# A change to a kernel

A Trainium2 kernel in raw Bass. Each change is traced through the code before it is run; then its result is given, and at the end why.

## The inputs

From the reference program:

~~~python
kernel_name = 'mk_audio_tower_d2_tok_audfeat512_r4_019aff'
~~~

The reference program's inputs, by name, type and shape:

~~~text
x: float32 [32, 500, 64]
L0_tok_weight: float32 [128, 192]
L0_tok_bias: float32 [1, 128]
L0_attn_theta_log: float32 [256]
L0_attn_nu_log: float32 [256]
L0_attn_gamma_log: float32 [256]
L0_attn_B_re: float32 [256, 128]
L0_attn_B_im: float32 [256, 128]
L0_attn_C_re: float32 [128, 256]
L0_attn_C_im: float32 [128, 256]
L0_attn_D: float32 [128, 128]
L0_ffn_gate_weight: float32 [16, 128]
L0_ffn_w1: float32 [16, 512, 128]
L0_ffn_w2: float32 [16, 128, 512]
L1_attn_Wq: float32 [128, 128]
L1_attn_Wk: float32 [128, 128]
L1_attn_Wv: float32 [128, 128]
L1_attn_Wo: float32 [128, 128]
L1_attn_idx_sample: int32 [38]
L1_ffn_w1: float32 [64, 128, 256]
L1_ffn_b1: float32 [64, 256]
L1_ffn_w2: float32 [64, 256, 128]
L1_ffn_b2: float32 [64, 128]
L1_ffn_router_w: float32 [128, 64]
L1_ffn_router_b: float32 [64]
~~~

## The kernel

This version passes the check below. Parts that the changes do not touch are left out, as marked.

~~~python
from contextlib import ExitStack
import concourse.bass as bass
from concourse import mybir
ALU = mybir.AluOpType
ACT = mybir.ActivationFunctionType
X = mybir.AxisListType.X
F32 = mybir.dt.float32
F16 = mybir.dt.float16
BF16 = mybir.dt.bfloat16
I32 = mybir.dt.int32
U32 = mybir.dt.uint32
B, L, D = 32, 166, 128
# ... lines 13 to 21 left out
E0, FF0 = 16, 512
FC = FF0 // 128
E1, FF1, TOP1 = 64, 256, 42
HC = FF1 // 128
NH, DH = 8, 16
# ... lines 27 to 29 left out
GE, NG = 16, 4
TW, CW = 128, 384
NTW, NCW = 42, 14
# ... lines 33 to 41 left out
CUT = -2.5e38
WARM = 8
# ... lines 44 to 50 left out
PI2_C = 6.283185307179586 - 6.28125 - 0.0019350051879882812
def chunk(c):
    return bass.ts(c, CH)
class Kernel:
# ... lines 55 to 63 stand in the diff
GC = GB * LC
TIMES = LC + STEP - 1
TABLE_ANGLE = 60
class RecurrenceTables:
    def __init__(self, nc, k, ctx):
        def sb(name, shape, dt=F32):
            return ctx.enter_context(nc.sbuf_tensor(f"lru_{name}", shape, dt))
# ... lines 71 to 75 left out
        self.ex = sb("ex", [128, 7, 4])
# ... lines 77 to 84 left out
        self.work = sb("work", [128, 2, STEP, 128])
# ... lines 86 to 101 left out
        self.done = k.semaphore("lru_tables_ready")
# ... lines 103 to 105 left out
    def sync_weights(self, sp):
        for dst, name in ((self.w_cr[:, 0], "c_re"), (self.w_cr[:, 1], "c_im"), (self.w_b[:, 0, :], "b_re"),
                          (self.w_b[:, 1, :], "b_im"), (self.w_d[:], "d")):
            sp.dma_start(dst, self.k.a[name]).then_inc(self.weights_in, 16)
# ... lines 110 to 115 left out
    def pool_diagonals(self, pool, ident):
        pool.wait_ge(self.factors_made, 1)
        shape = [128, 2 * STEP, 128]
        for m in range(2):
            factor = self.factor[:, m, :, 0:STEP]
            for p in range(2):
                self.nc.gpsimd.tensor_tensor(self.on_diag[:, m, p], ident.unsqueeze(1).broadcast_to([128, STEP, 128]),
                                             factor[:, p].unsqueeze(2).broadcast_to([128, STEP, 128]), ALU.mult).then_inc(self.diag_made, 1)
# ... lines 124 to 130 left out
    def act_turned_inputs(self, act):
        act.wait_ge(self.gammas, 1)
        act.wait_ge(self.b_product, 1)
        for p in range(2):
            turned = self.k.bank[:, 7, 2 * p * 128:(2 * p + 2) * 128]
            self.nc.scalar.activation(self.b_turned[:, p, 0:2].rearrange("p q d -> p (q d)"), turned, ACT.Copy,
                                      scale=self.par[:, 2, p:p + 1]).then_inc(self.done, 1)
            self.nc.scalar.activation(self.b_turned[:, p, 2], turned[:, 128:], ACT.Copy, scale=self.gamma[:, p:p + 1]).then_inc(self.done, 1)
    def act_sines(self, act):
        act.wait_ge(self.step, TABLE_ANGLE)
        self.nc.scalar.activation(self.ang[:, 1], self.ang[:, 0], ACT.Sin).then_inc(self.sine, 1)
        self.nc.scalar.activation(self.ang[:, 2], self.ang[:, 0], ACT.Sin, scale=0.5).then_inc(self.sine, 1)
    def dve_tables(self, dve, made, count):
        par, ex, bits, mag, ph = self.par, self.ex, self.bits, self.mag, self.ph
# ... lines 145 to 151 left out
        def exponential(out, x, cols):
# ... lines 153 to 159 left out
            src, dst = w[4], w[5]
            for c in (1.0 / 720, 1.0 / 120, 1.0 / 24, 1.0 / 6, 0.5, 1.0):
                step(v.scalar_tensor_tensor(dst, src, c, w[3], ALU.add, ALU.mult))
                src, dst = dst, src
# ... lines 164 to 196 left out
        dve.wait_ge(made, count)
# ... lines 198 to 203 left out
        for m, turn in enumerate((ang[:, 2], ang[:, 1])):
# ... lines 205 to 207 left out
    def dve_out_tables(self, dve):
        v, work, w_out, w_cr, factor = self.nc.vector, self.work, self.w_out, self.w_cr, self.factor
        n = [0]
        for p in range(2):
# ... lines 212 to 215 left out
            for q, (x, y) in enumerate(((f_re, f_im), (f_neg, f_re))):
# ... lines 217 to 219 left out
                v.tensor_tensor(work[:, 1], c_im, y, ALU.mult).then_inc(self.out_made, 1)
                dve.wait_ge(self.out_made, n[0] + 1)
                v.tensor_tensor(w_out[:, 1:, p, q], work[:, 0], work[:, 1], ALU.subtract).then_inc(self.out_made, 1)
                n[0] += 2
def constants_and_tokens(nc, k, x, w_tok, bias, tables):
    with ExitStack() as ctx:
# ... lines 226 to 239 left out
        def _(sp):
# ... lines 241 to 249 left out
        def _(pool):
# ... lines 251 to 254 left out
            g.memset(k.sel[:], 0.0).then_inc(blank, 1)
            g.memset(k.hm[:], 1.0).then_inc(blank, 1)
            g.memset(k.mean_w[:], 1.0 / D).then_inc(made, 1)
            g.memset(k.ones[:], 1.0).then_inc(made, 1)
# ... lines 259 to 275 left out
        def _(pe):
# ... lines 277 to 291 left out
        def _(dve):
            tables.dve_tables(dve, made, MADE)
        @block.scalar
        def _(act):
# ... lines 296 to 304 left out
def norm_statistics(nc, k, name, table, pieces=None, width=CH, tile=HALF, count=NC):
    tiles = count * (width // tile)
    with ExitStack() as ctx:
# ... lines 308 to 317 left out
        if pieces:
            @block.sync
            def _(sp):
                k.expert_weights.sync_pieces(sp, *pieces)
            @block.gpsimd
            def _(pool):
                k.expert_weights.pool_pieces(pool, *pieces)
        def span(c):
            return bass.ts(c, width)
        def chunks(eng, work, ahead=1):
# ... lines 328 to 334 left out
        def _(pe):
# ... lines 336 to 339 left out
            def work(c, j):
# ... lines 341 to 351 left out
        def _(dve):
# ... lines 353 to 371 left out
        def _(act):
# ... lines 373 to 380 left out
def recurrence(nc, k, tables):
    a = k.a
    with ExitStack() as ctx:
        def sb(name, shape, dt=F32):
            return ctx.enter_context(nc.sbuf_tensor(f"lru_{name}", shape, dt))
        def sem(name):
            return k.semaphore(f"lru_{name}")
# ... lines 388 to 391 left out
        UB = 3
        diag = sb("diag", [128, 2, 4, HALF])
        ut = sb("ut", [128, UB, STEP, GC])
# ... lines 395 to 418 left out
        y_ready = sem("y_ready")
# ... lines 420 to 428 left out
        def _(sp):
# ... lines 430 to 438 left out
        def _(pool):
# ... lines 440 to 452 left out
        def _(act):
            sc = nc.scalar
# ... lines 455 to 457 left out
            def widen(n):
# ... lines 459 to 463 left out
                sc.activation(wide[:, j], wst[:, j, :], ACT.Copy, scale=1.0 / SHARE).then_inc(w_wide, 1)
            act.wait_ge(lag_product, 1)
            sc.activation(lags[:].rearrange("p j d -> p (j d)"), k.bank[:, 6, :], ACT.Copy).then_inc(lag_ready, 1)
# ... lines 467 to 469 left out
        def _(dve):
# ... lines 471 to 476 left out
            def normed(c):
                g, at = c // PERG, c % PERG * 2
                if g >= UB:
                    dve.wait_ge(y_ready, STEP * (g - UB + 1))
# ... lines 481 to 488 left out
            def state_part(g, p):
# ... lines 490 to 498 left out
                v.tensor_tensor(va[:, 1], va[:, 1], vb[:, 0], ALU.subtract).then_inc(joined, 1)
# ... lines 500 to 510 left out
                if g >= 2:
                    dve.wait_ge(y_ready, STEP * (g - 1))
# ... lines 513 to 515 left out
            def add(g, i):
                n = STEP * g + i
                steps = LC if i < L % STEP else LC - 1
                dve.wait_ge(y_ready, n + 1)
# ... lines 520 to 528 left out
            v.memset(ut[:], 0.0).then_inc(blank, 1)
# ... lines 530 to 558 left out
        def _(pe):
# ... lines 560 to 591 left out
            def output(g, i):
# ... lines 593 to 604 left out
                last.then_inc(y_ready, 1)
# ... lines 606 to 630 left out
class Normed:
    def __init__(self, nc, k, ctx, name, width=CH, tile=HALF):
# ... lines 633 to 635 left out
        self.ut = ctx.enter_context(nc.sbuf_tensor(f"{name}_ut", [128, 2, width], F32))
# ... lines 637 to 639 left out
    def pool_diagonal(self, pool, c, j):
        k, shape = self.k, [128, self.tiles, self.tile]
        pool.wait_ge(self.spread, c + 1)
        self.nc.gpsimd.tensor_tensor(
            self.diag[:, j], k.ident[:, 0:self.tile].unsqueeze(1).broadcast_to(shape),
            k.rstd[:, bass.ts(c, self.tiles)].unsqueeze(2).broadcast_to(shape), ALU.mult).then_inc(self.diag_ready, 1)
# ... lines 646 to 649 left out
    def dve_start(self, dve):
        dve.sem_inc(self.spread, 2)
# ... lines 652 to 655 left out
def first_mixture(nc, k):
    a = k.a
    with ExitStack() as ctx:
        def sb(name, shape, dt=F32):
            return ctx.enter_context(nc.sbuf_tensor(f"m0_{name}", shape, dt))
        def sem(name):
            return k.semaphore(f"m0_{name}")
# ... lines 663 to 668 left out
        scale = sb("scale", [128, NTW])
        u_tok = sb("u_tok", [128, NTW, 2, 128], F16)
        rows = sb("rows", [128, NTW, E0 + 8])
# ... lines 672 to 677 left out
        before = sb("before", [128, 128], F16)
# ... lines 679 to 689 left out
        past = sb("past", [128, NST, E0 - 1])
        owner = sb("owner", [128, NST])
        owner_i = sb("owner_i", [1, NST], I32)
        owned = sb("owned", [NST, 2, E0])
# ... lines 694 to 703 stand in the diff
        first = sem("token_first")
        second = sem("token_second")
        s = sem("routing_step")
        expd = sem("exp_ready")
# ... lines 708 to 710 left out
        shared = sem("weights_ready")
# ... lines 712 to 723 left out
        y_ready = sem("y_ready")
        y_kept = sem("y_kept")
# ... lines 726 to 731 left out
        def span(c):
            return slice(c * CW, (c + 1) * CW)
# ... lines 734 to 740 left out
        def _(sp):
# ... lines 742 to 749 left out
        @block.gpsimd
        def _(pool):
            g = nc.gpsimd
            g.memset(before[:], 1.0).then_inc(made, 1)
# ... lines 754 to 759 stand in the diff
            g.memset(going[:, :, 0:1], 0.0).then_inc(made, 1)
            g.affine_select(out=before[:], in_=before[:], compare_op=ALU.is_ge, fill=0.0, base=-1,
                            pattern=[[1, 128]], channel_multiplier=-1).then_inc(made, 1)
            pool.wait_ge(k.zeroed, 16)
            pool.wait_ge(second, NCW)
            pool.wait_ge(slots, 1)
            for n in range(NTW):
                rows_n = min(TW, T - n * TW)
# ... lines 768 to 771 left out
        def _(act):
            sc = nc.scalar
            sc.activation(gi[:, 0:128], k.ident[:], ACT.Copy).then_inc(gate_in, 1)
            sc.activation(scale[:], k.rstd[:, 0:NTW], ACT.Copy, scale=1.0 - SHARE).then_inc(scaled, 1)
            act.wait_ge(scaled, 1)
            for b in range(NCW):
# ... lines 778 to 783 left out
            sc.activation(gap[:], gap[:], ACT.Exp).then_inc(expd, 1)
            for c in range(NCW):
# ... lines 786 to 788 left out
                sc.activation(rt[:, span(c)], k.bank[0:E0, c % 4, 0:CW], ACT.Copy).then_inc(rt_ready, 1)
            load_table(nc, k, 1, ACT.Silu)
            for j in range(PARTS * NST):
                act.wait_ge(up, j + 1)
                sc.activation(set_banks(j), set_banks(j), ACT.Silu).then_inc(silu, 1)
        @block.vector
        def _(dve):
            v = nc.vector
            n = [0]
            def link(ins):
                n[0] += 1
                ins.then_inc(s, 1)
                dve.wait_ge(s, n[0])
# ... lines 802 to 814 left out
            dve.wait_ge(second, NCW)
# ... lines 816 to 818 left out
            v.tensor_tensor(gap[:], rows[:, :, 0:E0], wide(top[:, :, 0]), ALU.subtract).then_inc(s, 1)
# ... lines 820 to 828 left out
            v.memset(mask[T - (NTW - 1) * TW:, :, NTW - 1:], 0.0).then_inc(counted, 1)
# ... lines 830 to 838 left out
            count, whole, ends, start = few[:, 0], few[:, 1], few[:, 2], few[:, 3]
# ... lines 840 to 857 left out
            v.tensor_tensor(wt[:], gap[:], wide(tot[:, 1]), ALU.mult).then_inc(shared, 1)
            for i in range(late.count // 2):
                late.dve_piece(dve, i)
            link(v.tensor_tensor(past[:], line[:].unsqueeze(2).broadcast_to([128, NST, E0 - 1]),
                                 ends[:, 0:E0 - 1].unsqueeze(1).broadcast_to([128, NST, E0 - 1]), ALU.is_ge))
            link(v.tensor_reduce(owner[:], past[:], X, ALU.add))
            v.tensor_copy(owner_i[:], owner[0:1]).then_inc(owners, 1)
            v.tensor_scalar(count, upto[:, :, NTW - 1], 1.0, None, ALU.max)
            v.tensor_scalar(owned[:, 0], ends[0:NST], tile_no[0:NST, 0:1], None, ALU.is_gt)
# ... lines 867 to 870 left out
            link(v.reciprocal(few[:, 4], count))
            link(v.tensor_tensor(owned[:, 0], owned[:, 0], few[0:NST, 4], ALU.mult))
            for i in range(late.count // 2, late.count):
                late.dve_piece(dve, i)
            for j in range(PARTS * NST):
                dve.wait_ge(silu, j + 1)
                v.tensor_reduce(part[:, j // PARTS, j % PARTS * FP:(j % PARTS + 1) * FP], set_banks(j), X, ALU.add).then_inc(summed, 1)
            dve.wait_ge(parts_turned, 1)
# ... lines 879 to 886 stand in the diff
        @block.tensor
        def _(pe):
            t = nc.tensor
            warm_up(nc, k)
            pe.wait_ge(gate_in, 17)
            for b in range(NCW):
                if b >= 4:
                    pe.wait_ge(second, b - 3)
                for q in range(3):
                    m = 3 * b + q
                    last = t.matmul(token_banks(b)[:, q], k.hc[:, m * TW:(m + 1) * TW], gi[:], start=True, stop=True)
# ... lines 898 to 904 left out
            pe.wait_ge(shared, 1)
            for c in range(NCW):
# ... lines 907 to 911 left out
            pe.wait_ge(rt_ready, NCW)
# ... lines 913 to 939 left out
                                    start=(x == 0 and f == 0), stop=(x == E0 - 1 and f == FC - 1))
            last.then_inc(y_ready, 1)
            pe.wait_ge(y_kept, 1)
# ... lines 943 to 949 stand in the diff
            return ctx.enter_context(nc.sbuf_tensor(f"ch_{name}", shape, dt))
        self.nc, self.k = nc, k
        self.cand = sb("cand", [128, L + 8])
        self.best = sb("best", [128, 8])
        self.chosen = sb("chosen", [128, L])
        self.count = sb("count", [128, L])
# ... lines 956 to 961 left out
        self.kept = k.semaphore("ch_counts_kept")
        self.n = 0
    def link(self, dve, ins):
        self.n += 1
        ins.then_inc(self.step, 1)
        dve.wait_ge(self.step, self.n)
# ... lines 968 to 984 left out
    def dve_number(self, dve, g):
# ... lines 986 to 991 left out
        v.tensor_tensor(self.count[:], self.count[:], self.chosen[:], ALU.mult).then_inc(self.counted, 1)
        dve.wait_ge(self.counted, g + 1)
        v.tensor_copy(self.rank[:, g], self.count[:]).then_inc(self.kept, 1)
# ... lines 995 to 1000 left out
    def dve_keep(self, dve, g, cols):
        dve.wait_ge(self.turned, g + 1)
        self.nc.vector.tensor_copy(self.rank_t[:, :, g * 128:(g + 1) * 128],
                                   self.k.bank[0:HALF, 6, cols:cols + 256].rearrange("p (a b) -> p a b", a=2)).then_inc(self.kept, 1)
def sparse_attention(nc, k):
    a = k.a
    with ExitStack() as ctx:
        def sb(name, shape, dt=F32):
            return ctx.enter_context(nc.sbuf_tensor(f"at_{name}", shape, dt))
        def sem(name):
            return k.semaphore(f"at_{name}")
# ... lines 1012 to 1027 left out
        with ExitStack() as first:
            def sb1(name, shape, dt=F32):
                return first.enter_context(nc.sbuf_tensor(f"at_{name}", shape, dt))
            norm = Normed(nc, k, first, "at")
            ut = norm.ut
# ... lines 1033 to 1071 left out
            def _(sp):
# ... lines 1073 to 1075 left out
                sp.dma_start(idx[:], a["idx"].partition_broadcast(HALF)).then_inc(small_in, 16)
                k.expert_weights.sync_pieces(sp, *PIECES_SAMPLE)
            @block.gpsimd
            def _(pool):
# ... lines 1080 to 1105 left out
            def _(act):
                def work(c, j):
# ... lines 1108 to 1110 left out
                    nc.scalar.activation(qt[:, j], k.bank[:, 2, 0:CH], ACT.Copy).then_inc(q_copied, 1)
                    act.wait_ge(kt_ready, c + 1)
                    nc.scalar.activation(kt_all[:, chunk(c)], k.bank[:, 3, 0:CH], ACT.Copy).then_inc(kt_copied, 1)
# ... lines 1114 to 1126 left out
            def _(dve):
                v = nc.vector
                n = [0]
                def link(ins):
                    n[0] += 1
                    ins.then_inc(step, 1)
                    dve.wait_ge(step, n[0])
# ... lines 1134 to 1142 left out
                def work(c, j):
                    for b in range(2):
# ... lines 1145 to 1147 left out
                        v.tensor_tensor(ksm[:, b], k.bank[:, 6, b * 64:b * 64 + NS + 1].unsqueeze(1).broadcast_to([128, NH, NS + 1]),
                                        k.hm[:].unsqueeze(2).broadcast_to([128, NH, NS + 1]), ALU.mult).then_inc(ks_masked, 1)
# ... lines 1150 to 1153 left out
                    for q in range(4):
# ... lines 1155 to 1157 left out
                        sc = score_bank(j, q).rearrange("p (h s) -> p h s", h=NH)
                        dve.wait_ge(sc_ready, m + 1)
                        v.tensor_reduce(peak[:, q % 2], sc[:, :, 0:NS], X, ALU.max).then_inc(peaked, 1)
                        dve.wait_ge(peaked, m + 1)
                        v.tensor_tensor(m_all[:, q % 2, bass.ds((2 * c + q // 2) * NH, NH)], peak[:, q % 2],
                                        sc[:, :, NS:NS + 1].rearrange("p a b -> p (a b)"), ALU.subtract).then_inc(measured, 1)
# ... lines 1164 to 1188 left out
            def _(pe):
# ... lines 1190 to 1219 left out
                def work(c, j):
# ... lines 1221 to 1263 left out
def attend(nc, k, q_all, kt_all, v_all, v_mean, w_o, hmu, choice, expand, uline, urow, hmt):
    with ExitStack() as ctx:
        def sb(name, shape, dt=F32):
            return ctx.enter_context(nc.sbuf_tensor(f"att_{name}", shape, dt))
        def sem(name):
            return k.semaphore(f"att_{name}")
# ... lines 1270 to 1284 left out
        rows = sem("rank_rows")
# ... lines 1286 to 1312 left out
        def _(act):
# ... lines 1314 to 1351 left out
        def _(dve):
# ... lines 1353 to 1434 left out
        def _(pe):
            t = nc.tensor
            def rank_rows(b, gb, at):
# ... lines 1438 to 1442 left out
                last.then_inc(rows, 1)
# ... lines 1444 to 1461 left out
            def turn(b, x):
                if not exists(b):
                    return
                pe.wait_ge(normed, 2 * b + 2)
                if exists(b - 1):
                    pe.wait_ge(pt_ready, b)
                for half in range(2):
                    for g in range(2):
                        q = half * 2 + g
                        last = t.transpose(k.bank[0:HALF, 3, q * GR:(q + 1) * GR], prob[:, x % 2, g, half * HALF:(half + 1) * HALF],
                                           k.ident[0:GR, 0:GR])
                last.then_inc(turned, 1)
# ... lines 1474 to 1523 left out
            pe.wait_ge(choice.kept, 3)
# ... lines 1525 to 1534 left out
PIECES = 4
PIECE = GE * HC * 128 // PIECES
GROUP = 2 * PIECES
PIECES_N3, PIECES_SAMPLE, PIECES_SENDING = (0, 3), (3, 2 * GROUP), (2 * GROUP, NG * GROUP)
class ExpertWeights:
    def __init__(self, nc, k, ctx):
        def sb(name, shape, dt=F32):
            return ctx.enter_context(nc.sbuf_tensor(f"ew_{name}", shape, dt))
# ... lines 1543 to 1556 left out
    def sync_load(self, sp, n):
        src = self.k.a["e_w1"] if n % GROUP < PIECES else self.k.a["e_w2"]
# ... lines 1559 to 1561 left out
        sp.dma_start(self.raw[:, n % 2, :], src[:, first:first + PIECE]).then_inc(self.raw_in[n % 2], 16)
    def sync_keep(self, sp, n):
# ... lines 1564 to 1567 left out
        sp.dma_start(self.k.kept[n // GROUP - 1, :, 2 * mat:2 * mat + 2, cols], self.made[:, n % 2]).then_inc(self.k.kept_out[n % 2], 16)
# ... lines 1569 to 1577 left out
    def pool_pieces(self, pool, first, end):
        g = self.nc.gpsimd
        for n in range(first, end):
# ... lines 1581 to 1588 left out
            g.tensor_tensor(left, raw, out[:, 0], ALU.subtract).then_inc(self.raw_read, 1)
# ... lines 1590 to 1593 left out
class LateWeights:
    def __init__(self, nc, k, ctx):
        def sb(name, shape, dt=F32):
            return ctx.enter_context(nc.sbuf_tensor(f"lw_{name}", shape, dt))
# ... lines 1598 to 1607 left out
        self.count = self.end - self.first
    def sync_pieces(self, sp):
        def load(i):
# ... lines 1611 to 1613 left out
            src = self.k.a["e_w1"] if n % GROUP < PIECES else self.k.a["e_w2"]
# ... lines 1615 to 1617 left out
            sp.dma_start(self.raw[:, i % 2, :], src[:, first:first + PIECE]).then_inc(self.raw_in[i % 2], 16)
        load(0)
        load(1)
        for i in range(self.count):
# ... lines 1622 to 1625 left out
            sp.dma_start(self.k.kept[n // GROUP - 1, :, 2 * mat:2 * mat + 2, cols], self.made[:, i % 2]).then_inc(self.kept_out[i % 2], 16)
    def sync_kept(self, sp):
        for p in range(2):
            sp.wait_ge(self.kept_out[p], 16 * self.count // 2)
    def act_piece(self, act, i):
# ... lines 1631 to 1636 left out
        self.nc.scalar.activation(self.made[:, j, 0], self.raw[:, j], ACT.Copy).then_inc(self.rounded, 1)
        if i >= 2:
            act.wait_ge(self.split, i - 1)
        self.nc.scalar.activation(self.wide[:, j], self.raw[:, j], ACT.Copy, scale=1.0 / SHARE).then_inc(self.widened, 1)
# ... lines 1641 to 1646 left out
def second_mixture(nc, k, out):
    a = k.a
    with ExitStack() as ctx:
        def sb(name, shape, dt=F32):
            return ctx.enter_context(nc.sbuf_tensor(f"m1_{name}", shape, dt))
        def sem(name):
            return k.semaphore(f"m1_{name}")
        drop = E1 - TOP1
        HW = WB // 2
        PT = 2 * CW // TW
        NP = NCW // 2
        TB = WB // TW
        PARTS_Y = ((0, 4), (4, TB))
        KEEP = 4
        TURN_AT = 5
# ... lines 1662 to 1668 stand in the diff
        u_second = sb("u_second", [128, TP], F16)
# ... lines 1670 to 1675 stand in the diff
        comb = sb("comb", [E1, 2, 2 * CW])
        acc = k.hc
        hidden = sb("hidden", [128, 2, WB])
        h0 = sb("h0", [128, KEEP, 2, WB], F16)
# ... lines 1680 to 1683 left out
        u_low = sem("u_low")
        logits = sem("logits")
        copied = sem("logits_copied")
        s = sem("routing_step")
        least = sem("least_found")
# ... lines 1689 to 1694 stand in the diff
        comb_ready = sem("comb_ready")
        bias_ready = sem("bias_product")
        acc_ready = sem("acc_ready")
        up = [sem(f"up{c}") for c in range(HC)]
        gelu = [sem(f"gelu{c}") for c in range(HC)]
        first_of = [sem(f"hidden_first{c}") for c in range(HC)]
        second_of = [sem(f"hidden_second{c}") for c in range(HC)]
        passed_pool = sem("pool_passed")
        y_ready = [sem(f"y_ready{q}") for q in range(2)]
# ... lines 1704 to 1713 left out
        def span(c):
            return slice(c * CW, (c + 1) * CW)
        def banks0(x):
            return k.bank[:, 2 * (x % 2):2 * (x % 2) + 2, 0:HW]
        banks1 = k.bank[:, 4:6, 0:HW]
# ... lines 1719 to 1725 stand in the diff
                if grp >= 2:
                    sp.wait_ge(y_ready[1], (grp - 1) * NWB * GE + KEEP)
                for m in range(4):
                    sp.dma_start(k.weights[:, grp % 2, m], k.kept[grp - 1, :, m]).then_inc(group_in, 16)
# ... lines 1730 to 1739 left out
        def _(pool):
            g = nc.gpsimd
            g.memset(row[:, :, :, E1:E1 + 8], SENT).then_inc(filled, 1)
            for c in range(2):
                norm.pool_diagonal(pool, c, c)
            def u_lows(c):
                pool.wait_ge(u_high, c + 1)
                g.tensor_tensor(u_second[:, span(c)], ut[:, c % 2], u_first[:, span(c)], ALU.subtract).then_inc(u_low, 1)
            def ahead(c):
                if c >= NCW:
                    return
# ... lines 1751 to 1764 stand in the diff
                    pool.wait_ge(gelu[1], it + 1)
                    pool.wait_ge(y_ready[1], it - 1 + KEEP)
                    pool.sem_inc(passed_pool, 1)
                    g.tensor_scalar(h1[:, x, 0], hidden[:, x], 1.0 - SHARE, 1.0, ALU.mult, ALU.mult).then_inc(first_of[1], 1)
                    pool.wait_ge(first_of[1], it + 1)
                    g.tensor_tensor(h1[:, x, 1], hidden[:, x], h1[:, x, 0], ALU.subtract).then_inc(second_of[1], 1)
        @block.scalar
        def _(act):
            sc = nc.scalar
            load_table(nc, k, 2, ACT.Exp)
            def u_highs(c):
                if c >= NCW:
                    return
                act.wait_ge(norm.u_ready, c + 1)
                sc.activation(u_first[:, span(c)], ut[:, c % 2], ACT.Copy, scale=1.0 - SHARE).then_inc(u_high, 1)
            def comb_copies(p):
                act.wait_ge(turned, p + 1)
                sc.activation(two(comb[:, p % 2]), k.bank[0:E1, 2:4, 0:CW], ACT.Copy).then_inc(comb_ready, 1)
# ... lines 1783 to 1790 stand in the diff
                for n in range(PT):
                    last = sc.activation(ex[:, j, n], row[:, j, n, 0:E1], ACT.Exp, scale=-1.0, bias=red[:, j, 0, n:n + 1],
                                         accum_out=red[:, j, 1, n:n + 1])
                last.then_inc(exp1, 1)
# ... lines 1795 to 1797 left out
                if p >= 2:
                    biases(p - 2)
                act.wait_ge(inverted, p + 1)
                for n in range(PT):
# ... lines 1802 to 1807 stand in the diff
            act.sem_inc(second_of[1], 2)
            load_table(nc, k, 0, ACT.Gelu)
            def expert(grp, tb, e, x):
                it = number(grp, tb, e)
                act.wait_ge(up[0], it + 1)
                sc.activation(banks0(x), banks0(x), ACT.Gelu, bias=b1[:, bass.ds(grp * GE + e, 1), 0]).then_inc(gelu[0], 1)
                act.wait_ge(up[1], it + 1)
                act.wait_ge(second_of[1], it + 1)
                sc.activation(two(hidden[:, x % 2]), banks1, ACT.Gelu, bias=b1[:, bass.ds(grp * GE + e, 1), 1]).then_inc(gelu[1], 1)
                act.wait_ge(gelu[0], it + 1)
                act.wait_ge(y_ready[1], it + 1)
                sc.activation(two(h0[:, x, 0]), banks0(x), ACT.Copy, scale=1.0 - SHARE).then_inc(first_of[0], 1)
            for grp in range(NG):
                with act.Fori(0, NWB) as tb:
                    with act.Fori(0, GE // KEEP) as ee:
                        for x in range(KEEP):
                            expert(grp, tb, KEEP * ee + x, x)
        @block.vector
        def _(dve):
            v = nc.vector
            n = [0]
            def link(ins):
                n[0] += 1
                ins.then_inc(s, 1)
                dve.wait_ge(s, n[0])
            norm.dve_start(dve)
            def apply(c):
                if c >= NCW:
                    return
                if c >= 2:
                    dve.wait_ge(logits, c - 1)
                    dve.wait_ge(u_low, c - 1)
                norm.dve_apply(dve, c, c % 2)
            def tiles(op):
                for m in range(PT):
# ... lines 1843 to 1845 left out
            apply(1)
            dve.wait_ge(small_in, 64)
            dve.wait_ge(filled, 1)
# ... lines 1849 to 1882 stand in the diff
                x = it % KEEP
                dve.wait_ge(first_of[0], it + 1)
                v.tensor_tensor(two(h0[:, x, 1]), banks0(it), two(h0[:, x, 0]), ALU.subtract).then_inc(second_of[0], 1)
            def add(it):
# ... lines 1887 to 1892 stand in the diff
                        dve.wait_ge(y_added[q], it - (NWB - 1) * GE + 1 if it % GE == 0 else it + 1)
                    for n in range(start, end):
                        m = tb * TB + n
                        last = v.scalar_tensor_tensor(acc[:, m * TW:(m + 1) * TW], y[q][:, (n - start) * TW:(n - start + 1) * TW],
                                                      shares[:, m, e:e + 1], acc[:, m * TW:(m + 1) * TW], ALU.mult, ALU.add)
                    last.then_inc(y_added[q], 1)
            def residual(tb):
                dve.wait_ge(sums_turned, tb + 1)
                for q, (start, end) in enumerate(PARTS_Y):
                    h = k.h[:, tb * WB + start * TW:tb * WB + end * TW]
                    last = v.tensor_tensor(h, h, k.bank[:, 4 + q, 0:(end - start) * TW], ALU.add)
                last.then_inc(h_added, 1)
            steps = NG * NWB * GE
            for it in range(steps):
                second(it - 1)
                tb = it // GE - (NG - 1) * NWB
                if tb >= 1 and it % GE == TURN_AT:
                    residual(tb - 1)
                add(it - 2)
# ... lines 1912 to 1916 left out
        def _(pe):
            t = nc.tensor
            def logits_of(c):
                pe.wait_ge(norm.u_ready, c + 1)
# ... lines 1921 to 1928 stand in the diff
                if p:
                    pe.wait_ge(comb_ready, p)
                for m in range(PT):
                    last = t.transpose(k.bank[0:E1, 2 + m // 3, m % 3 * TW:(m % 3 + 1) * TW], shares[:, p * PT + m], k.ident[:])
                last.then_inc(turned, 1)
            def biases(p):
                pe.wait_ge(comb_ready, p + 1)
                if p:
                    pe.wait_ge(acc_ready, p)
                for m in range(PT):
                    last = t.matmul(k.bank[:, 6 + m // 3, m % 3 * TW:(m % 3 + 1) * TW], comb[:, p % 2, m * TW:(m + 1) * TW], b2[:],
                                    start=True, stop=True)
                last.then_inc(bias_ready, 1)
# ... lines 1942 to 1944 left out
            for p in range(NP):
                for c in (2 * p, 2 * p + 1):
                    logits_of(c)
                    if c + 2 < NCW:
                        norm.pe_spread(pe, c + 2, c % 2)
                if p:
# ... lines 1951 to 1959 stand in the diff
                    pe.wait_ge(second_of[0], it + 1)
                elif not isinstance(it, int) or it:
                    pe.wait_ge(gelu[1], it)
                bank = banks1 if c else banks0(e)
                at = bass.ds((e * HC + c) * 128, 128)
                for m, uu in enumerate((u_first, u_second)):
                    for q in range(2):
                        last = t.matmul(bank[:, q], k.weights[:, grp % 2, m, at], uu[:, bass.ds(tb * WB + q * HW, HW)],
                                        start=(m == 0), stop=(m == 1))
                last.then_inc(up[c], 1)
            def down_of(grp, tb, e, q):
                it = number(grp, tb, e)
                start, end = PARTS_Y[q]
                pe.wait_ge(y_added[q], it + 1)
                if q == 0:
                    for c in range(HC):
                        pe.wait_ge(first_of[c], it + 1)
                        pe.wait_ge(second_of[c], it + 3)
                for n in range(start, end):
                    for c, factors in enumerate((h0[:, e % KEEP], h1[:, e % 2])):
# ... lines 1980 to 1983 left out
                last.then_inc(y_ready[q], 1)
            def sums(tb):
                for q in range(2):
                    pe.wait_ge(y_added[q], (NG - 1) * NWB * GE + (tb + 1) * GE + 1)
                for q, (start, end) in enumerate(PARTS_Y):
                    for n in range(start, end):
                        m = tb * TB + n
                        last = t.transpose(k.bank[:, 4 + q, (n - start) * TW:(n - start + 1) * TW], acc[:, m * TW:(m + 1) * TW], k.ident[:])
                last.then_inc(sums_turned, 1)
            def block_of_tokens(grp, tb, older_block, following, done=None):
                for e in range(GE):
# ... lines 1995 to 1999 left out
                    up_of(grp, tb, e, 1)
                    if older:
                        down_of(*older, 1)
                    if e + 1 < GE:
                        up_of(grp, tb, e + 1, 0)
                    elif following:
                        if following[0] != grp:
                            pe.wait_ge(group_in, 64 * following[0])
                        up_of(*following, 0, 0)
# ... lines 2009 to 2018 stand in the diff
                if last_group:
                    for tb in range(1, NWB - 1):
                        block_of_tokens(grp, tb, (grp, tb - 1), (grp, tb + 1), tb - 1)
# ... lines 2022 to 2029 left out
def audio_tower(nc, a, out):
    k = Kernel()
    k.a = a
    with ExitStack() as ctx:
        def sb(name, shape, dt=F32):
            return ctx.enter_context(nc.sbuf_tensor(name, shape, dt))
        early = []
        def semaphore(name):
            early.append(nc.alloc_semaphore(name=name))
            return early[-1]
        k.semaphore = lambda name: ctx.enter_context(nc.semaphore(name))
        k.bank = ctx.enter_context(nc.psum_tensor("bank", [128, 8, 512], F32))
        k.h = sb("h", [128, TP])
        k.hc = sb("hc", [128, TP])
# ... lines 2044 to 2046 left out
        k.ones = sb("ones", [128, 128])
        k.cells = sb("cells", [1, 8])
        k.hm = sb("hm", [128, NH])
        k.sel = sb("sel", [128, E0 + 1, 128], F16)
# ... lines 2051 to 2055 left out
        k.kept = nc.dram_tensor("expert_factors", (NG - 1, 128, 4, GE * HC * 128), F16, kind="Internal").ap()
# ... lines 2057 to 2114 left out
~~~

## The check

Each version is built for the chip and then run in the instruction-level simulator with its race detector on. The run must end, and the outputs must be finite and agree with the reference within bounds. A version can fail by a data race, a semaphore race, a deadlock, NaN or inf, wrong values, a read of memory that it has not written, or a refusal by the build. The simulator fills memory that was never written with NaN and refuses most reads of bytes that still belong to an earlier tile.

## Change 1, to the kernel above

~~~diff
--- before.py
+++ after.py
@@ -55,9 +55,9 @@
     pass
 def load_table(nc, k, n, function):
     nc.scalar.activation(k.cells[:, n + 1:n + 2], k.cells[:, 0:1], function)
-def warm_up(nc, k):
-    for _ in range(WARM):
-        nc.tensor.matmul(k.bank[:, 7, :], k.sel[:, 0, :], k.sel[:, 0:4, :].rearrange("p a b -> p (a b)"), start=True, stop=True)
+def warm_up(nc, k, bank=7, count=WARM):
+    for _ in range(count):
+        nc.tensor.matmul(k.bank[:, bank, :], k.sel[:, 0, :], k.sel[:, 0:4, :].rearrange("p a b -> p (a b)"), start=True, stop=True)
 STEP = 4
 LC = -(-L // STEP)
 GB = 8
@@ -694,10 +694,11 @@
         part = sb("part", [128, NST, FC])
         part_t = sb("part_t", [NST, FC * 128])
         hsum = sb("hsum", [128, FC, E0 * E0])
-        ym = sb("ym", [E0, 128])
+        ym = sb("ym", [128, 128])
         xt = sb("xt", [128, RING, 2, ST], F16)
         rt = k.hc[0:E0, :]
         gate_in = sem("gate_in")
+        cleared = sem("outputs_cleared")
         made = sem("made")
         scaled = sem("rstd_scaled")
         product = sem("token_product")
@@ -754,6 +755,7 @@
             g.memset(every[:], 1.0).then_inc(made, 1)
             g.memset(going[:], 1.0).then_inc(made, 1)
             g.memset(hsum[:], 0.0).then_inc(made, 1)
+            g.memset(ym[:], 0.0).then_inc(cleared, 1)
             g.iota(line[:], [[1, NST]], base=0, channel_multiplier=0, allow_small_or_imprecise_dtypes=True).then_inc(made, 1)
             g.iota(tile_no[:], [[0, 1]], base=0, channel_multiplier=1, allow_small_or_imprecise_dtypes=True).then_inc(made, 1)
             pool.wait_ge(made, 6)
@@ -879,8 +881,9 @@
             v.tensor_copy(part_t[:], k.bank[0:NST, 0, :]).then_inc(parts_kept, 1)
             dve.wait_ge(by_expert, 1)
             v.tensor_copy(hsum[:, :, 0:E0 * E0:E0 + 1], k.bank[:, 1, 0:FC * E0].rearrange("p (f e) -> p f e", f=FC)).then_inc(gathered, 1)
+            dve.wait_ge(cleared, 1)
             dve.wait_ge(y_ready, 1)
-            v.tensor_copy(ym[:], k.bank[0:E0, 7, 0:128]).then_inc(y_kept, 1)
+            v.tensor_copy(ym[0:E0], k.bank[0:E0, 7, 0:128]).then_inc(y_kept, 1)
             for c in range(NCW):
                 dve.wait_ge(out, c + 1)
                 v.tensor_tensor(k.h[:, span(c)], k.h[:, span(c)], k.bank[:, c % 4, 0:CW], ALU.add).then_inc(added, 1)
@@ -943,7 +946,7 @@
             for c in range(NCW):
                 if c >= 4:
                     pe.wait_ge(added, c - 3)
-                t.matmul(k.bank[:, c % 4, 0:CW], ym[:], rt[:, span(c)], start=True, stop=True).then_inc(out, 1)
+                t.matmul(k.bank[:, c % 4, 0:CW], ym[:], k.hc[:, span(c)], start=True, stop=True).then_inc(out, 1)
 class Choice:
     def __init__(self, nc, k, ctx):
         def sb(name, shape, dt=F32):
@@ -1662,7 +1665,7 @@
         norm = Normed(nc, k, ctx, "m1", CW, TW)
         ut = norm.ut
         router = sb("router", [128, E1])
-        rb = sb("rb", [128, E1])
+        rb = sb("rb", [1, E1])
         b1 = sb("b1", [128, E1, HC])
         b2 = sb("b2", [E1, 128])
         u_first = sb("u_first", [128, TP], F16)
@@ -1670,6 +1673,7 @@
         row = sb("row", [128, 2, PT, E1 + 8])
         work = sb("work", [128, PT, E1 + 8])
         ex = sb("ex", [128, 2, PT, E1])
+        kept = sb("kept", [128, PT, E1])
         shares = sb("shares", [128, NTW, E1])
         red = sb("red", [128, 2, 6, PT])
         best = sb("best", [128, PT, 8])
@@ -1689,6 +1693,9 @@
         exp1 = sem("first_exp")
         inverted = sem("total_inverted")
         exp2 = sem("second_exp")
+        marked = sem("kept_marked")
+        masked = sem("dropped_masked")
+        chosen = sem("dropped_marked")
         shared = sem("share_ready")
         share_ready = sem("token_share_ready")
         turned = sem("comb_turned")
@@ -1719,7 +1726,7 @@
         y = [k.bank[:, 6 + q, 0:(end - start) * TW] for q, (start, end) in enumerate(PARTS_Y)]
         @block.sync
         def _(sp):
-            for dst, src in ((router[:], a["router"]), (rb[:], a["router_b"].partition_broadcast(128)), (b1[:], a["e_b1"]),
+            for dst, src in ((router[:], a["router"]), (rb[:], a["router_b"]), (b1[:], a["e_b1"]),
                              (b2[:], a["e_b2"])):
                 sp.dma_start(dst, src).then_inc(small_in, 16)
             def weights(grp):
@@ -1751,14 +1758,24 @@
                 u_lows(c)
                 if c + 2 < NCW:
                     norm.pool_diagonal(pool, c + 2, c % 2)
+            def shares_of(p):
+                pool.wait_ge(shared, p + 1)
+                g.tensor_tensor(shares[:, p * PT:(p + 1) * PT], ex[:, p % 2], red[:, p % 2, 5].unsqueeze(2).broadcast_to([128, PT, E1]),
+                                ALU.mult).then_inc(share_ready, 1)
             ahead(0)
             ahead(1)
             for p in range(NP):
                 ahead(2 * p + 2)
                 ahead(2 * p + 3)
-                pool.wait_ge(shared, p + 1)
-                g.tensor_tensor(shares[:, p * PT:(p + 1) * PT], ex[:, p % 2], red[:, p % 2, 5].unsqueeze(2).broadcast_to([128, PT, E1]),
-                                ALU.mult).then_inc(share_ready, 1)
+                if p:
+                    shares_of(p - 1)
+                if p < NP - 1:
+                    pool.wait_ge(chosen, p + 1)
+                    pool.wait_ge(exp2, p + 1)
+                    g.tensor_scalar(kept[:], work[:, :, 0:E1], CUT, 1.0, ALU.is_gt, ALU.mult).then_inc(marked, 1)
+                    pool.wait_ge(marked, p + 1)
+                    g.tensor_tensor(ex[:, p % 2], kept[:], ex[:, p % 2], ALU.mult).then_inc(masked, 1)
+            shares_of(NP - 1)
             with pool.Fori(0, NG * NWB * GE // 2) as i:
                 for x in range(2):
                     it = 2 * i + x
@@ -1783,8 +1800,17 @@
             def biases(p):
                 act.wait_ge(bias_ready, p + 1)
                 sc.activation(two(acc[:, 2 * p * CW:2 * (p + 1) * CW]), k.bank[:, 6:8, 0:CW], ACT.Copy).then_inc(acc_ready, 1)
+            def rows(p):
+                if p >= NP:
+                    return
+                for q in range(2):
+                    act.wait_ge(logits, 2 * p + q + 1)
+                    sc.activation(row[:, p % 2, q * PT // 2:(q + 1) * PT // 2, 0:E1],
+                                  k.bank[:, 4 + q, 0:PT // 2 * E1].rearrange("p (n e) -> p n e", e=E1), ACT.Copy,
+                                  scale=-1.0).then_inc(copied, 1)
             u_highs(0)
             u_highs(1)
+            rows(0)
             for p in range(NP):
                 j = p % 2
                 act.wait_ge(least, p + 1)
@@ -1802,6 +1828,7 @@
                     last = sc.activation(ex[:, j, n], ex[:, j, n], ACT.Exp, scale=red[:, j, 2, n:n + 1], bias=red[:, j, 3, n:n + 1])
                 last.then_inc(exp2, 1)
                 u_highs(2 * p + 3)
+                rows(p + 1)
             comb_copies(NP - 1)
             biases(NP - 2)
             biases(NP - 1)
@@ -1849,34 +1876,35 @@
             for p in range(NP):
                 j = p % 2
                 r = red[:, j]
-                for q in range(2):
-                    dve.wait_ge(logits, 2 * p + q + 1)
-                    last = v.scalar_tensor_tensor(row[:, j, q * PT // 2:(q + 1) * PT // 2, 0:E1],
-                                                  k.bank[:, 4 + q, 0:PT // 2 * E1].rearrange("p (n e) -> p n e", e=E1), -1.0,
-                                                  rb[:].unsqueeze(1).broadcast_to([128, PT // 2, E1]), ALU.mult, ALU.subtract)
-                    last.then_inc(copied, 1)
                 dve.wait_ge(copied, 2 * p + 2)
                 v.tensor_reduce(r[:, 0], row[:, j, :, 0:E1], X, ALU.min).then_inc(least, 1)
                 apply(2 * p + 2)
                 tiles(lambda m: v.max(best[:, m], row[:, j, m]))
+                if p:
+                    dve.wait_ge(marked, p)
                 tiles(lambda m: v.match_replace(work[:, m], best[:, m], row[:, j, m], MARK))
                 dve.wait_ge(exp1, p + 1)
                 link(v.reciprocal(r[:, 2], r[:, 1]))
                 v.tensor_scalar(r[:, 3], r[:, 2], -1.0, None, ALU.mult).then_inc(inverted, 1)
                 apply(2 * p + 3)
+                if p:
+                    dve.wait_ge(masked, p)
+                    link(v.tensor_reduce(red[:, 1 - j, 4], ex[:, 1 - j], X, ALU.add))
+                    v.reciprocal(red[:, 1 - j, 5], red[:, 1 - j, 4]).then_inc(shared, 1)
                 for last_round in (False, True):
                     tiles(lambda m: v.max(best[:, m], work[:, m]))
                     if last_round:
                         link(v.memset(best[:, :, drop % 8:8], SENT))
                     tiles(lambda m: v.match_replace(work[:, m], best[:, m], work[:, m], MARK))
+                if p < NP - 1:
+                    dve.sem_inc(chosen, 1)
+                    continue
                 dve.wait_ge(exp2, p + 1)
                 link(v.scalar_tensor_tensor(ex[:, j], work[:, :, 0:E1], CUT, ex[:, j], ALU.is_gt, ALU.mult))
                 link(v.tensor_reduce(r[:, 4], ex[:, j], X, ALU.add))
                 v.reciprocal(r[:, 5], r[:, 4]).then_inc(shared, 1)
-            dve.sem_inc(second_of[0], 2)
             for q in range(2):
                 dve.sem_inc(y_added[q], 1)
-            dve.wait_ge(acc_ready, NP)
             def second(it):
                 if it < 0:
                     return
@@ -1887,6 +1915,8 @@
                 if it < 0:
                     return
                 tb, e = it // GE % NWB, it // (GE * NWB) * GE + it % GE
+                if it == 0:
+                    dve.wait_ge(acc_ready, NP)
                 for q, (start, end) in enumerate(PARTS_Y):
                     dve.wait_ge(y_ready[q], it + 1 + q * KEEP)
                     if it >= NWB * GE or it % GE:
@@ -1921,8 +1951,9 @@
                 if c >= 2:
                     pe.wait_ge(copied, c - 1)
                 for q in range(CW // TW):
-                    last = t.matmul(k.bank[:, 4 + c % 2, q * E1:(q + 1) * E1], ut[:, c % 2, q * TW:(q + 1) * TW], router[:],
-                                    start=True, stop=True)
+                    tile = k.bank[:, 4 + c % 2, q * E1:(q + 1) * E1]
+                    t.matmul(tile, ut[:, c % 2, q * TW:(q + 1) * TW], router[:], start=True, stop=False)
+                    last = t.matmul(tile, k.ones[0:1, :], rb[:], start=False, stop=True)
                 last.then_inc(logits, 1)
             def turn(p):
                 pe.wait_ge(share_ready, p + 1)
@@ -1951,9 +1982,6 @@
                     turn(p - 1)
                 if p >= 2:
                     biases(p - 2)
-            turn(NP - 1)
-            biases(NP - 2)
-            biases(NP - 1)
             def up_of(grp, tb, e, c):
                 it = number(grp, tb, e)
                 if c == 0:
@@ -2009,10 +2037,16 @@
                     if done is not None and e == TURN_AT - 1:
                         pe.wait_ge(gelu[1], number(grp, tb, e) + 1)
                         sums(done)
+            biases(NP - 2)
             pe.wait_ge(k.expert_weights.split, GROUP)
+            pe.wait_ge(u_low, NCW)
+            pe.sem_inc(second_of[0], 2)
+            pe.sem_inc(y_ready[1], KEEP)
+            warm_up(nc, k, 0, 3 * WARM)
+            up_of(0, 0, 0, 0)
+            turn(NP - 1)
+            biases(NP - 1)
             pe.wait_ge(acc_ready, NP)
-            pe.sem_inc(y_ready[1], KEEP)
-            up_of(0, 0, 0, 0)
             for grp in range(NG):
                 last_group = grp == NG - 1
                 block_of_tokens(grp, 0, (grp - 1, NWB - 1) if grp else None, (grp, 1))
~~~

### Trace

1. Hunks in order.
- `warm_up` gains `bank` and `count`; the defaults keep bank 7 and 8 matmuls.
- First mixture: `ym` goes from [16,128] to [128,128]; new semaphore `cleared`; a Pool memset of `ym`; DVE waits on it and writes `ym[0:E0]`; the final matmul reads all of `ym` and `k.hc`.
- Second mixture: `rb` is [1,64] and loaded without broadcast; new `kept` [128,6,64]; new semaphores `marked`, `masked`, `chosen`.
- Pool: `shares_of(p - 1)` now runs in iteration p, after both `ahead` calls, followed by two masking operations.
- ACT: `rows(p)` takes over the copy of bank 4/5 into `row`.
- DVE: `copied` production removed; the total and reciprocal of pair p-1 move into iteration p; `chosen` is incremented; the `acc_ready` wait moves into `add(0)`.
- PE: a bias matmul is added per tile; the last `turn`/`biases` move behind a warm-up and `up_of(0, 0, 0, 0)`.

2. `ym`. It stays 512 bytes per partition. Pool writes 128 rows and increments `cleared`. DVE waits `cleared` 1 and then `y_ready` 1, writes rows 0 to 15 and increments `y_kept`; PE waits `y_kept` 1. Both writers are ordered before the read. The memset uses its own semaphore, so `pool.wait_ge(made, 6)` is not disturbed.

3. Could rows 16 to 127 of `k.hc` hold NaN, which zero weights would not hide? The tile matmuls read `k.hc[:, m * TW:(m + 1) * TW]` for m = 0..41, all 128 rows and 42*128 = 5376 = 14*384 columns, as valid data. `rt` overwrites rows 0 to 15 only, and `pe.wait_ge(rt_ready, NCW)` covers that. Zero times finite values adds nothing.

4. Bias matmul. `k.ones[0:1, :]` is [1,128] and `rb` [1,64], so the product is the bias in 128 rows. Both operands start at partition 0. The group opens with `start=True` and the next matmul has `start=False` on the same tile. The Trainium skill's PSUM page says a first matmul clears the bank's bits, so tile q+1 clears those of tile q; tile q is already complete and keeps its data. The sign agrees: old -logit - rb, new -(logit + rb). The layout of `a["router_b"]` and PE's wait on `small_in` are in left-out lines, so nothing is concluded from them.

5. `rows(p)`. It waits `logits` 2p+1 and 2p+2 and gives `copied` 2p+2, which DVE awaits. PE waits `copied` c-1 before reusing the bank. `rows(p + 1)` overwrites the slot of pair p-1 after `inverted` p+1, which DVE gives past its pair p-1 reads. Pool's fill touches columns 64 to 71 only. ACT may read PSUM. This closes.

6. `kept`, `work`, `ex`. Pool reads `work` after `chosen` p+1. DVE waits `marked` p before rewriting `work`, and `masked` p before summing `ex[:, 1 - j]`. The counts fit: at p=1 both need 1, produced in Pool iteration 0. That Pool iteration needs `chosen` 1 and `exp2` 1, both from iteration 0 of DVE and ACT. No cycle here.

7. The delayed share. Does something on which Pool waits before `shares_of(p - 1)` need that share? Pool iteration p starts with `ahead(2 * p + 2)` and `ahead(2 * p + 3)`. The first statement of `ahead` past its bound test is `u_lows(c)`, which does `pool.wait_ge(u_high, c + 1)`. At p=1 these wait for `u_high` 5 and then 6.
ACT gives `u_high` 1 and 2 before the loop. Iteration 0 ends with `u_highs(2 * p + 3)`, that is c=3, so c=2 also comes within iteration 0. The sixth comes from `u_highs(5)`, printed at the end of iteration 1, after `act.wait_ge(inverted, p + 1)` and the second exponentials.

8. What stands before that on ACT in iteration 1? The old loop body is fully printed except lines 1795 to 1797, between `last.then_inc(exp1, 1)` and `if p >= 2:`. After the loop only `comb_copies(NP - 1)` is called. PE's `biases(p - 2)` in the loop needs `comb_ready` p-1, so copies 0 to NP-2 must be made inside ACT's loop. The only room is those three lines, which must also hold `u_highs(2 * p + 2)`.
The copy cannot be of pair p, since in the passing code its share needs `exp2` p+1, given later in the same ACT iteration. With NP-2 made by iteration NP-1, its index is p-1. The form is fixed by printed counts: at p=1, `comb_copies(0)` runs before the second exponentials and before `u_highs(5)`.

9. Following `comb_copies(0)`: it waits `turned` 1. That comes from PE's `turn(0)` in PE iteration 1, which waits `share_ready` 1. The only producer is `shares_of(0)` on Pool, in Pool iteration 1, behind `ahead(5)`. `ahead(5)` waits `u_high` 6, which ACT gives only after `comb_copies(0)`.
The cycle: Pool `u_lows(5)` -> ACT `u_highs(5)` -> ACT `comb_copies(0)` -> PE `turn(0)` -> Pool `shares_of(0)` -> Pool `u_lows(5)`.

10. Does another increment break it? `share_ready` is incremented only in `shares_of`, `turned` only in `turn`, and `u_high` only in `u_highs`. No `sem_inc` is printed for any of them. `ahead` returns early only for c >= 14, while here c=5. In the old order `shares_of(0)` ended Pool iteration 0, needing nothing later than iteration 0 of ACT and DVE, so `comb_copies(0)` could be met; the one-iteration delay without moving `ahead(2 * p + 3)` closes the ring.

11. Is Pool's iteration 1 reached? Pool iteration 0: `ahead(2)`, `ahead(3)` need `u_high` 4, given in ACT iteration 0, which has no copy of an earlier pair. Then `chosen` 1 and `exp2` 1 arrive. The stall is met at p=1 on every schedule.

12. Remaining places. The tail on PE comes after the stall. Its warm-up writes bank 0 before `up_of(0, 0, 0, 0)` on the same engine, whose first matmul starts a new group. `kept` adds 1536 bytes per partition; the total cannot be formed.

13. Weighing: the cycle of steps 7 to 9 is certain on every schedule and is met early in the second mixture. The source layout of `router_b` and the unseen space total are the only earlier risks, and nothing printed shows a fault there. The forecast is a deadlock among Pool, ACT and PE at pair 1.

Verdict before the run: it deadlocks (chance of passing: 6 in 100).

### Result

The version deadlocked.

~~~text
DeadlockException: Deadlock detected!
simulate(): machine quiescent with 34 timeline(s) still parked — deadlock:
  core 0 I-10318: parked on SemWait { wait: SyncWait { sync_type: semaphore, id: 246, ant_name: Some("m1_y_ready1"), wait_mode: sem_ge_imm, wait_value: Some(100), wait_reg: None }, receive_overhead_ns: 0 }
  core 0 I-10373: parked on SemWait { wait: SyncWait { sync_type: semaphore, id: 218, ant_name: Some("m1_u_high"), wait_mode: sem_ge_imm, wait_value: Some(6), wait_reg: None }, receive_overhead_ns: 35 }
  core 0 I-10515: parked on SemWait { wait: SyncWait { sync_type: semaphore, id: 232, ant_name: Some("m1_comb_turned"), wait_mode: sem_ge_imm, wait_value: Some(1), wait_reg: None }, receive_overhead_ns: 8 }
[cut]
~~~

## Trying a fix

Step 9 of the trace found this ring at pair 1. In the message, "I-10373" on "m1_u_high" at 6 is Pool in `u_lows(5)`; "I-10515" on "m1_comb_turned" at 1 is ACT in `comb_copies(0)`. "m1_y_ready1" at 100 fits the wait for a later weight group; the list is cut.

~~~diff
--- before.py
+++ after.py
@@ -1767,7 +1767,7 @@
             for p in range(NP):
                 ahead(2 * p + 2)
-                ahead(2 * p + 3)
                 if p:
                     shares_of(p - 1)
+                ahead(2 * p + 3)
                 if p < NP - 1:
                     pool.wait_ge(chosen, p + 1)
~~~

Behind `ahead(2 * p + 2)`, `shares_of(p - 1)` now waits only for `shared` p, which DVE gives after `apply(2 * p + 3)`; that asks for `u_low` 2p+2, complete in Pool iteration p-1. `turn(p - 1)`, `comb_copies(p - 1)` and `u_highs(2 * p + 3)` can follow, then `ahead(2 * p + 3)`. Pool's wait for 6 shows that `u_highs(4)` precedes `comb_copies(0)`. No count or space changes. The risk is a fault in the unrun later pairs or reordered tail. Chance of passing: 84 in 100.

The patched version passed the check.

The pass confirms that moving `shares_of(p - 1)` ahead of `ahead(2 * p + 3)` cures the deadlock, and that the rest of change 1 holds together in this check; no hunk was tested alone, and the patched version was not run on a chip. The delayed share is kept. Change 1 put both chunks before the delayed share; in the patch only `ahead(2 * p + 2)` stands before it, and `u_lows(2 * p + 3)` and `pool_diagonal` for chunk 2p+5 stand behind `shared` p again, as they did before change 1. The patch therefore also needs `u_highs(2 * p + 2)` to come before `comb_copies(p - 1)` in ACT's left-out lines; the message shows this at pair 1, and the pass fits it at the later pairs. No other printed place needs the same mend.

## Why change 1 failed

The rule comes from the code: a ring cannot move when each increment still awaited in it stands, on its own engine, behind a wait that depends on another of them. Before the change, the share of pair p-1 stood on Pool ahead of chunks 2p+2 and 2p+3; the change put it behind both. A chip would hang too (not run): the Trainium skill's page on debugging hangs names unsatisfiable semaphore waits as a cause.

The trace in hindsight. The forecast was right, and by the real cause; steps 7 to 9 decided it.

Step 8 rested on left-out lines, inferring the place of `comb_copies(p - 1)`; the wait on `m1_comb_turned` supports it. Step 8 likewise inferred that `u_highs(2 * p + 2)` is called in those lines, and Pool's wait for 6 rather than 5 shows that chunk 4's call had come. Step 7 says that ACT's iteration 0 ends with `u_highs(2 * p + 3)`; in the changed version `rows(p + 1)` follows it, which leaves the ring as it is.

The doubts about the layout of `router_b` and about space are settled for this check, since the patched version keeps both. No second fault showed.

To carry over. When a change moves one engine's output behind further waits, list the waits that now stand before it on that engine, and follow each to its producer to see whether that producer waits, directly or through other engines, for the moved output.
